# A change to a kernel

A Trainium2 kernel in raw Bass. Each change is traced through the code before it is run; then its result is given, and at the end why.

## The inputs

The reference program's inputs, by name, type and shape:

~~~text
x: float32 [4, 256, 256]
fside_BxS2xS2_0: float32 [4, 256, 256]
ctx_1024: float32 [4, 256, 128]
mask_BxS2_bf1: bool [4, 256]
L0_ffn_w1: float32 [704, 256]
L0_ffn_w2: float32 [704, 256]
L0_ffn_w3: float32 [256, 704]
L1_xattn_Wq: float32 [256, 2048]
L1_xattn_Wk: float32 [128, 1024]
L1_xattn_Wv: float32 [128, 1024]
L1_xattn_Wo: float32 [2048, 256]
L1_ffn_router_weight: float32 [8, 256]
L1_ffn_sh_gate: float32 [1024, 256]
L1_ffn_sh_up: float32 [1024, 256]
L1_ffn_sh_down: float32 [256, 1024]
L1_ffn_r_gate: float32 [128, 256]
L1_ffn_r_up: float32 [128, 256]
L1_ffn_r_down: float32 [256, 128]
~~~

## The kernel

This version passes the check below. Parts that the changes do not touch are left out, as marked.

~~~python
from contextlib import ExitStack
import concourse.bass as bass
from concourse import mybir
F32 = mybir.dt.float32
F32R = mybir.dt.float32r
BF16 = mybir.dt.bfloat16
U8 = mybir.dt.uint8
ALU = mybir.AluOpType
ACT = mybir.ActivationFunctionType
AX = mybir.AxisListType
P = 128
NB, T, D = 4, 256, 256
NT, ND = T // P, D // P
I = 128
H, DH = 16, 128
PAIRS = H // 2
BIT = 704
BIT_FULL = BIT // P
BIT_REST = BIT - BIT_FULL * P
BIT_CHUNKS = BIT_FULL + 1
INTER, ROUTED = 1024, 128
FFN = INTER + ROUTED
FFN_CHUNKS = FFN // P
NR = 8
LN_EPS, Q_EPS, BIT_EPS = 1e-5, 1e-6, 1e-8
QMAX = 127.0
MAGIC = 1.5 * 2.0 ** 23
MASKED = 1e30
SCALE = float(DH) ** -0.5
LINKS = 29
# ... lines 31 to 36 stand in the diff
        def sb(name, shape, dt=F32, stack=ctx):
            return stack.enter_context(nc.sbuf_tensor(name, shape, dt))
        def sem(name):
            return ctx.enter_context(nc.semaphore(name))
        bank = {n: ctx.enter_context(nc.psum_tensor("bank_" + n, [P, 512], F32))
                for n in ("qa", "s0", "s1", "pt", "u", "o", "x0", "x1")}
        CHUNK_BANKS = (bank["s0"], bank["s1"], bank["pt"])
        NEXT_BANKS = (bank["x1"], bank["u"], bank["pt"])
        PREP_BANKS = (bank["qa"], bank["o"])
        with ExitStack() as raw:
            wq_raw = sb("wq_raw", [P, H, D], F32, raw)
            wo_raw = sb("wo_raw", [P, H, D], F32, raw)
            gate_raw = sb("gate_raw", [P, ND, FFN], F32, raw)
            up_raw = sb("up_raw", [P, ND, FFN], F32, raw)
            down_raw = sb("down_raw", [P, FFN_CHUNKS, D], F32, raw)
            xn_next = sb("xn_next", [P, H, D], F32, raw)[:, H - (NB - 1) * NT:H, :]
        a_lo = sb("a_lo", [P, H, ND, P], F32R)
        c_lo = sb("c_lo", [P, H, D], F32R)
        gate_lo = sb("gate_lo", [P, ND, FFN], F32R)
        up_lo = sb("up_lo", [P, ND, FFN], F32R)
        down_lo = sb("down_lo", [P, FFN_CHUNKS, D], F32R)
        c_hi = sb("c_hi", [P, H, D], F32R)
        a_hi = sb("a_hi", [P, H, ND, P], F32R)
        gate_hi = sb("gate_hi", [P, ND, FFN], F32R)
        up_hi = sb("up_hi", [P, ND, FFN], F32R)
# ... lines 62 to 72 left out
        mask8 = sb("mask8", [P, T], U8)
# ... lines 74 to 80 left out
        xt_hi = sb("xt_hi", [P, ND, T], F32R)
        xt_lo = sb("xt_lo", [P, ND, T], F32R)
# ... lines 83 to 135 left out
        S = {}
        for n in """consts x0_in x_in mask_in gu_in guT0_in guT_in cx_in w12_in w3_in wk_in wv_in router_in out_done
                    abs_done gamma_mm bit_q12 bit_r3 bit_q3 w12_ready w3_ready
                    prep_mm prep_hi prep_lo ffn_w_hi ffn_w_lo_pool ffn_w_lo_dve router_hi router_lo
# ... lines 140 to 143 left out
                    q_prod q_wscale q_hs q_tanh q_gu q_sigm q_act q_out q_x dve_self
                    bit_mm bit_sig bit_prod bit_hi bit_lo bit_y bit_x
                    ctx_hi ctx_lo mask_row
                    qa_mm qa_h qa_l s_mm s_min s_exp s_inv s_norm t_mm t_h t_l u_mm u_h u_l o_mm
                    att_x route_mm route_d route_sig route_w
                    ffn_mm ffn_sig ffn_prod ffn_hi ffn_lo ffn_lo_last ffn_y shared_x ffn_x""".split():
            S[n] = sem(n)
        for i in range(WQ_LOADS):
            for n in ("wq", "wo"):
                S[f"{n}{i}"] = sem(f"{n}{i}_in")
        for i in range(FFN_UNITS):
            S[f"ffn_w{i}"] = sem(f"ffn_w{i}_in")
        def f32(ap):
            return ap.bitcast(F32)
        def ffn_unit(u, tensors):
            which, half = u // 2, u % 2
            t = tensors[which]
            if which < 2:
                return t[:, half, :]
            n = FFN_CHUNKS * D // 2
            return t[:, :, :].rearrange("p c d -> p (c d)")[:, half * n:(half + 1) * n]
        block = ctx.enter_context(nc.Block())
        @block.sync
        def _(sp):
            def expert_weights(b):
                if not (isinstance(b, int) and b == 0):
                    sp.wait_ge(S["q_rounded"], 2 * b)
                    sp.wait_ge(S["ctx_lo"], b)
                sp.dma_start(gu[:, :, :], gu_in[b].rearrange("(o p) d -> p o d", p=P)).then_inc(S["gu_in"], 16)
                sp.dma_start(cx[:, :, :], ctx_in[b].rearrange("(o p) d -> p o d", p=P)).then_inc(S["cx_in"], 16)
                sp.dma_start(cxT[:, :], ctxT_in[b]).then_inc(S["cx_in"], 16)
                sp.dma_start(mask8[:, :], mask_in[b].partition_broadcast(P)).then_inc(S["mask_in"], 16)
            def turned_expert_weights(b, done):
                sp.dma_start(guT[:, b, :, :], guT_in[b].rearrange("(k p) o -> p k o", p=P)).then_inc(S[done], 16)
            def x_rows(dram, b):
                return dram[b].rearrange("(t p) d -> p t d", p=P)
            def store(b):
                sp.wait_ge(S["ffn_x"], b + 1)
                sp.dma_start(x_rows(out, b), x[:, b, :, :]).then_inc(S["out_done"], 16)
            sp.dma_start(x[:, 0, :, :], x_rows(x_in, 0)).then_inc(S["x0_in"], 16)
            turned_expert_weights(0, "guT0_in")
            expert_weights(0)
            def attention_weights(i):
                n = H // WQ_LOADS
                for name, raw, dram in (("wq", wq_raw, wqT_in), ("wo", wo_raw, wo_in)):
                    if i == 0:
                        kv, kv_in = (wkT, wkT_in) if name == "wq" else (wvT, wvT_in)
                        sp.dma_start(kv[:, :, :], kv_in.rearrange("(g p) d -> p g d", p=P)
                                     ).then_inc(S["wk_in" if name == "wq" else "wv_in"], 16)
                    sp.dma_start(raw[:, i * n:(i + 1) * n, :],
                                 dram[i * n * P:(i + 1) * n * P].rearrange("(h p) d -> p h d", p=P)
                                 ).then_inc(S[f"{name}{i}"], 16)
            attention_weights(0)
            for b in range(1, NB):
                sp.dma_start(x[:, b, :, :], x_rows(x_in, b)).then_inc(S["x_in"], 16)
            sp.dma_start(w12_raw[:, :, :], w12T_in.rearrange("(k p) n -> p k n", p=P)).then_inc(S["w12_in"], 16)
            attention_weights(1)
            sp.dma_start(w3_raw[:, 0:BIT_FULL, :], w3T_in[0:BIT_FULL * P].rearrange("(c p) d -> p c d", p=P)
                         ).then_inc(S["w3_in"], 16)
            sp.dma_start(w3_raw[0:BIT_REST, BIT_FULL, :], w3T_in[BIT_FULL * P:BIT]).then_inc(S["w3_in"], 16)
# ... lines 204 to 207 left out
            sp.dma_start(router_raw[:, :, :], routerT_in.rearrange("(k p) n -> p k n", p=P)
                         ).then_inc(S["router_in"], 16)
            for u in range(FFN_UNITS):
# ... lines 211 to 214 left out
                sp.dma_start(ffn_unit(u, RAW), src).then_inc(S[f"ffn_w{u}"], 16)
            with sp.Fori(0, NB - 1) as b:
# ... lines 217 to 219 left out
            sp.wait_ge(S["out_done"], 16 * NB)
        @block.tensor
        def _(pe):
# ... lines 223 to 285 left out
            def q_piece(n, b):
                if n == 0:
                    q_spread(b, 0)
                elif n == 1:
                    q_turn_rounded(b, 0)
                elif n == 2:
                    q_product(b, 0)
                elif n == 3:
                    q_turn_act(b)
                elif n == 4:
                    q_spread(b, 1)
                elif n == 5:
                    q_turn_rounded(b, 1)
                elif n == 6:
                    q_product(b, 1)
            def bit_up(b, c):
# ... lines 302 to 312 left out
                for at, col in sides:
                    for k in range(ND):
                        w = w12[:, k, col:col + P]
                        last = split_mm(dst[:, at:at + T], w, None, xt_hi[:, k, :], xt_lo[:, k, :], first, k == ND - 1)
# ... lines 317 to 344 left out
            def queries(b, h):
                p = h // 2
                if h % 2 == 0 and p >= 1:
                    pe.wait_ge(S["qa_l"], PAIRS * b + p)
                dst = bank["qa"][:, (h % 2) * T:(h % 2 + 1) * T]
                for k in range(ND):
                    last = split_mm(dst, a_hi[:, h, k, :], a_lo[:, h, k, :], xt_hi[:, k, :], xt_lo[:, k, :],
                                    k == 0, k == ND - 1)
                if h % 2 == 1:
                    last.then_inc(S["qa_mm"], 1)
# ... lines 355 to 389 left out
            def attention(b, beside=None):
                for h in range(H):
                    turn_probs(b, h)
                    if h + 4 < H:
                        queries(b, h + 4)
# ... lines 395 to 416 left out
                if c >= 3:
                    pe.wait_ge(S["ffn_prod"], FFN_CHUNKS * b + c - 2)
                dst = CHUNK_BANKS[c % 3]
                first = True
                for at, w_hi, w_lo in ((0, gate_hi, gate_lo), (T, up_hi, up_lo)):
                    for k in range(ND):
                        cols = slice(c * P, (c + 1) * P)
                        last = split_mm(dst[:, at:at + T], w_hi[:, k, cols], w_lo[:, k, cols], yt_hi[:, k, :],
                                        yt_lo[:, k, :], first, k == ND - 1)
                        first = False
                last.then_inc(S["ffn_mm"], 1)
            def ffn_down(b, c):
                pe.wait_ge(S["ffn_hi"], FFN_CHUNKS * b + c + 1)
                routed = c == FFN_CHUNKS - 1
                if routed:
                    pe.wait_ge(S["ffn_lo_last"], b + 1)
                else:
                    pe.wait_ge(S["ffn_lo"], (FFN_CHUNKS - 1) * b + c + 1)
                dst = bank["o"] if routed else bank["u"]
                for t in range(NT):
                    cols = slice(t * P, (t + 1) * P)
                    last = split_mm(dst[:, t * D:(t + 1) * D], act_hi[:, c % 3, cols], act_lo[:, c % 3, cols],
                                    down_hi[:, c, :], down_lo[:, c, :], t == 0 and (c == 0 or routed),
                                    c >= FFN_CHUNKS - 2)
                last.then_inc(S["ffn_y"], 1)
# ... lines 442 to 449 stand in the diff
            def ffn_layer(b, last):
                route(b)
                for c in range(FFN_CHUNKS + 2):
                    if not last and c in (1, 2):
                        pe.wait_ge(S["bit_prod"], BIT_CHUNKS * (b + 1) + 4 + c)
                    if 1 <= c < FFN_CHUNKS:
                        ffn_up(b, c)
                    if c == 2 and not last:
                        pe.wait_ge(S["bit_x"], b + 2)
                    if not last and c == 2:
                        att_turn(b + 1)
                    if c >= 2:
                        ffn_down(b, c - 2)
                    if not last and c == 5:
                        pe.wait_ge(S["lna_hi"], b + 2)
                        pe.wait_ge(S["lna_lo"], b + 2)
                        queries(b + 1, 0)
                        queries(b + 1, 1)
                    if not last and c == 7:
                        pe.wait_ge(S["ffn_prod"], FFN_CHUNKS * b + FFN_CHUNKS - 2)
                        pe.wait_ge(S["ctx_lo"], b + 2)
                        scores(b + 1, 0)
                    if not last and c == 8:
                        pe.wait_ge(S["ffn_prod"], FFN_CHUNKS * b + FFN_CHUNKS - 1)
                        scores(b + 1, 1)
                        queries(b + 1, 2)
                        queries(b + 1, 3)
# ... lines 477 to 523 left out
            q_piece(2, 0)
            prep_unit(4)
            prep_unit(5)
            q_piece(3, 0)
            pe.wait_ge(S["abs_done"], 4)
            pe.matmul(bank["u"][:, 0:4], ones[:, :], gsum[:, :], start=True, stop=True).then_inc(S["gamma_mm"], 1)
            prep_unit(6)
            q_piece(4, 0)
            prep_unit(7)
            q_piece(5, 0)
            q_piece(6, 0)
            prep_unit(8)
            q_turn_next()
            prep_unit(9)
            bit_turn(0)
            prep_unit(10)
            pe.wait_ge(S["w12_ready"], 2)
            def beside_bit(c):
                if c < 3:
                    prep_unit(11 + c)
                if c == 1:
                    pe.wait_ge(S["next_read"], 1)
            bit_layer(0, beside_bit)
            prep_unit(14)
            prep_unit(15)
# ... lines 549 to 560 stand in the diff
        @block.scalar
        def _(act):
            def split_hi(dst, src, done, scale=1.0):
                act.activation(dst, src, ACT.Copy, scale=scale).then_inc(done, 1)
            def ln_hi(b, kind, dst):
                act.wait_ge(S[kind + "_t"], b + 1)
                split_hi(dst[:, :, :].rearrange("p k t -> p (k t)"), bank["x0"][:, :], S[kind + "_hi"])
            def q_tanh(b):
                act.wait_ge(S["q_hs"], b + 1)
                act.activation(qw[:, 0:NT, 0:I], hs[:, :, 0:I], ACT.Tanh, scale=0.5).then_inc(S["q_tanh"], 1)
            def q_bf(b, s):
                act.wait_ge(S["q_turned"], 2 * b + s + 1)
                act.activation(qT[:, 0:2, :].rearrange("p a n -> p (a n)"), bank["x0"][:, :], ACT.Copy,
                               bias=-MAGIC).then_inc(S["q_bf"], 1)
            def q_wscale(b, s):
                act.wait_ge(S["q_prod"], 2 * b + s + 1)
                act.copy(wscale[:, :], bank["x1"][:, 0:D]).then_inc(S["q_wscale"], 1)
            def ctx_split_hi(b):
                act.wait_ge(S["cx_in"], 32 * (b + 1))
                act.copy(cx_hi[:, :, :], cx[:, :, :])
                act.copy(cxT_hi[:, :], cxT[:, :]).then_inc(S["ctx_hi"], 1)
            def queries_hi(b, p):
                act.wait_ge(S["qa_mm"], PAIRS * b + p + 1)
                split_hi(qa_hi[:, p % 2, :], bank["qa"][:, :], S["qa_h"])
            def exps(b, h, between=None):
                act.wait_ge(S["s_min"], H * b + h + 1)
                for t in range(NT):
                    row = prob[:, h % 2, t, :]
                    last = act.activation(row, row, ACT.Exp, scale=-1.0, bias=row_min[:, h % 2, t:t + 1],
                                          accum_out=row_sum[:, h % 2, t:t + 1])
                    if t == 0 and between is not None:
                        between()
                last.then_inc(S["s_exp"], 1)
            def probs_hi(b, h):
                act.wait_ge(S["t_mm"], H * b + h + 1)
                split_hi(pt_hi[:, :, :].rearrange("p s t -> p (s t)"), bank["pt"][:, :], S["t_h"])
            def mix_hi(b, h):
                act.wait_ge(S["u_mm"], H * b + h + 1)
                split_hi(ut_hi[:, :], bank["u"][:, 0:T], S["u_h"])
            MIX_AMID = (11, 12, 13)
            def attention(b, last):
                for h in range(H):
                    if h >= 1 and h - 1 not in MIX_AMID:
                        mix_hi(b, h - 1)
                    if not last and h == 12:
                        q_bf(b + 1, 1)
# ... lines 607 to 612 stand in the diff
                        if h == 5:
                            q_bf(b + 1, 0)
                        if h == 6:
                            q_wscale(b + 1, 0)
                        if h == 12:
                            q_wscale(b + 1, 1)
                    if h + 2 < H:
                        exps(b, h + 2, (lambda: mix_hi(b, h)) if h in MIX_AMID else None)
                    if not last:
                        if h == 6:
                            q_tanh(b + 1)
            def bit_sig(b, c):
                act.wait_ge(S["bit_mm"], BIT_CHUNKS * b + c + 1)
                src = CHUNK_BANKS[c % 3]
                if c < BIT_FULL:
                    act.activation(sig[:, c % 3, :], src[:, 0:T], ACT.Tanh, scale=0.5).then_inc(S["bit_sig"], 1)
                else:
                    act.activation(sig[BIT_REST:P, c % 3, :], src[0:BIT_REST, 0:T], ACT.Tanh, scale=0.5
                                   ).then_inc(S["bit_sig"], 1)
            def bit_high(b, c):
                act.wait_ge(S["bit_prod"], BIT_CHUNKS * b + c + 1)
                rows = P if c < BIT_FULL else BIT_REST
                act.copy(act_hi[0:rows, c % 3, :], act_raw[0:rows, c % 3, :]).then_inc(S["bit_hi"], 1)
            def ffn_high(b, c):
                act.wait_ge(S["ffn_prod"], FFN_CHUNKS * b + c + 1)
# ... lines 638 to 642 left out
            def batch(b, last):
                attention(b, last)
                mix_hi(b, H - 1)
                if not last:
                    for c in range(BIT_CHUNKS):
                        bit_sig(b + 1, c)
                        if c == 4:
                            ln_hi(b, "lnf", yt_hi)
                        bit_high(b + 1, c)
                else:
                    ln_hi(b, "lnf", yt_hi)
                for c in range(FFN_CHUNKS):
                    ffn_sig(b, c)
                    if not last and c == 8:
                        exps(b + 1, 0)
                    ffn_high(b, c)
                    if c == 1:
                        act.wait_ge(S["route_d"], b + 1)
                        act.activation(top_w[:, :, :], top_d[:, :, :], ACT.Tanh, scale=0.5).then_inc(S["route_sig"], 1)
                    if not last:
                        if c == 2:
                            ctx_split_hi(b + 1)
                        if c == 3:
                            ln_hi(b + 1, "lna", xt_hi)
                        if c == 5:
# ... lines 668 to 674 stand in the diff
                       c_hi[:, 2 * (k // 2):2 * (k // 2) + 2, :].rearrange("p h d -> p (h d)"))
                split_hi(dst, PREP_BANKS[k % 2][:, :], S["prep_hi"], scale=-SCALE if k % 2 == 0 else 1.0)
            def ffn_weights_hi(u):
                act.wait_ge(S[f"ffn_w{u}"], 16)
                act.copy(ffn_unit(u, HI), ffn_unit(u, RAW)
                         ).then_inc(S["ffn_w_hi"], 1)
            def magnitudes(w, raw, k):
                act.activation(w, raw, ACT.Abs, accum_out=gsum[0:w.shape[0], k:k + 1]).then_inc(S["abs_done"], 1)
            act.wait_ge(S["consts"], 2)
            prep_hi(0)
            prep_hi(1)
            prep_hi(2)
            prep_hi(3)
            q_bf(0, 0)
            act.wait_ge(S["w12_in"], 16)
            magnitudes(w12[:, :, 0:BIT], w12_raw[:, :, 0:BIT], 0)
            q_wscale(0, 0)
            q_tanh(0)
            magnitudes(w12[:, :, BIT:2 * BIT], w12_raw[:, :, BIT:2 * BIT], 1)
            act.wait_ge(S["w3_in"], 32)
            magnitudes(w3[:, 0:BIT_FULL, :], w3_raw[:, 0:BIT_FULL, :], 2)
            magnitudes(w3[0:BIT_REST, BIT_FULL, :], w3_raw[0:BIT_REST, BIT_FULL, :], 3)
            prep_hi(4)
            prep_hi(5)
            prep_hi(6)
            prep_hi(7)
            q_bf(0, 1)
            q_wscale(0, 1)
            prep_hi(8)
            act.wait_ge(S["bit_q12"], 1)
            for j in range(2):
                act.activation(w12[:, :, j * BIT:(j + 1) * BIT], w12_raw[:, :, j * BIT:(j + 1) * BIT], ACT.Copy,
                               bias=-MAGIC).then_inc(S["w12_ready"], 1)
                if j == 0:
                    prep_hi(9)
            ln_hi(0, "lnb", xt_hi)
            act.wait_ge(S["bit_q3"], 1)
            act.activation(w3[:, 0:BIT_FULL, :], w3_raw[:, 0:BIT_FULL, :], ACT.Copy, scale=0.5, bias=-0.5 * MAGIC
                           ).then_inc(S["w3_ready"], 1)
            act.activation(w3[0:BIT_REST, BIT_FULL, :], w3_raw[0:BIT_REST, BIT_FULL, :], ACT.Copy,
                           scale=0.5, bias=-0.5 * MAGIC).then_inc(S["w3_ready"], 1)
            prep_hi(10)
            act.wait_ge(S["w3_ready"], 2)
            for c in range(BIT_CHUNKS):
                bit_sig(0, c)
# ... lines 720 to 739 stand in the diff
            batch(NB - 1, True)
        @block.gpsimd
        def _(pool):
            def power(b, kind):
                pool.wait_ge(S[kind + "_ve"], b + 1)
                pool.tensor_tensor(ln_rstd[:, :], ln_ve[:, :], half_exp[:, 1, 0, :], ALU.pow
                                   ).then_inc(S[kind + "_pow"], 1)
            def q_roots(b0, b1):
                for sign in range(2):
                    last = pool.tensor_tensor(root0[:, sign, b0:b1, :], ratio0[:, sign, b0:b1, :],
                                              half_exp[:, sign, b0:b1, :], ALU.pow)
                last.then_inc(S["q_roots"], 1)
            def lnq_power(b0, b1):
                pool.wait_ge(S["lnq_ve"], 1 if b0 == 0 else 2)
                pool.tensor_tensor(lnq_rstd[:, b0:b1, :], lnq_rstd[:, b0:b1, :], half_exp[:, 1, b0:b1, :], ALU.pow
                                   ).then_inc(S["lnq_pow"], 1)
            def q_spread_diagonals(b, s):
                if s == 0:
                    pool.wait_ge(S["q_sis"], b + 1)
                    columns = [sis[:, i, k:k + 1] for i in range(2) for k in range(ND)]
                else:
                    pool.wait_ge(S["q_ratio"], b + 1)
                    pool.tensor_tensor(sis[:, :, 0], ratio1[:, :], half_exp[:, :, 0, 0], ALU.pow
                                       ).then_inc(S["q_root"], 1)
                    pool.wait_ge(S["q_root"], b + 1)
# ... lines 765 to 811 left out
            def batch(b, last):
# ... lines 813 to 841 left out
                if not last:
                    for c in range(2, BIT_CHUNKS):
                        bit_low(b + 1, c)
                    power(b + 1, "lna")
# ... lines 846 to 864 left out
            q_gate_up(0)
            q_act(0)
            lnq_power(1, NB)
            pool.wait_ge(S["lnq_pow"], 2)
            pool.wait_ge(S["x_in"], 16 * (NB - 1))
            pool.nop(nofuse=True)
            for b in range(1, NB):
                for t in range(NT):
                    last = pool.tensor_scalar(xn_next[:, (b - 1) * NT + t, :], x[:, b, t, :], lnq_mv[:, b, t, 0:1],
                                              lnq_rstd[:, b, t:t + 1], ALU.subtract, ALU.mult)
                if b == 1:
                    q_spread_diagonals(0, 1)
                if b == 2:
                    q_round(0, 1, 0)
                    q_round(0, 1, 1)
                    q_scale_diagonals(0, 1)
            last.then_inc(S["next_xn"], 1)
            q_residual(0)
            power(0, "lnb")
            def ffn_weights_lo(u):
                pool.wait_ge(S["ffn_w_hi"], u + 1)
                pool.tensor_tensor(ffn_unit(u, LO), ffn_unit(u, RAW), f32(ffn_unit(u, HI)), ALU.subtract
                                   ).then_inc(S["ffn_w_lo_pool"], 1)
            for c in range(BIT_CHUNKS):
                bit_low(0, c)
# ... lines 890 to 898 stand in the diff
        @block.vector
        def _(dve):
            links = {"base": 0, "n": 0}
            def link(ins):
                links["n"] += 1
                ins.then_inc(S["dve_self"], 1)
                dve.wait_ge(S["dve_self"], links["base"] + links["n"])
            def hold():
                dve.nop(nofuse=True)
            def ln_stats_of(b, kind):
                if kind == "lnb":
                    dve.wait_ge(S["q_x"], b + 1)
                hold()
                for t in range(NT):
                    last = dve.bn_stats(ln_stats[:, t, :], x[:, b, t, :])
                link(last)
                hold()
                for t in range(NT):
                    last = dve.bn_aggr(ln_mv[:, t, :], ln_stats[:, t, :])
                link(last)
                dve.tensor_scalar(ln_ve[:, :], ln_mv[:, :, 1], LN_EPS, None, ALU.add).then_inc(S[kind + "_ve"], 1)
            def ln_apply(b, kind):
                dve.wait_ge(S[kind + "_pow"], b + 1)
                for t in range(NT):
                    last = dve.tensor_scalar(xn[:, t, :], x[:, b, t, :], ln_mv[:, t, 0:1], ln_rstd[:, t:t + 1],
                                             ALU.subtract, ALU.mult)
                last.then_inc(S[kind + "_xn"], 1)
            def ln_lo(b, kind, hi, lo):
                dve.wait_ge(S[kind + "_hi"], b + 1)
                dve.tensor_tensor(lo[:, :, :].rearrange("p k t -> p (k t)"), bank["x0"][:, :],
                                  f32(hi[:, :, :].rearrange("p k t -> p (k t)")), ALU.subtract
                                  ).then_inc(S[kind + "_lo"], 1)
# ... lines 931 to 1036 left out
            def ctx_split_lo(b):
                dve.wait_ge(S["ctx_hi"], b + 1)
                dve.tensor_tensor(cx_lo[:, :, :], cx[:, :, :], f32(cx_hi[:, :, :]), ALU.subtract)
                dve.tensor_tensor(cxT_lo[:, :], cxT[:, :], f32(cxT_hi[:, :]), ALU.subtract).then_inc(S["ctx_lo"], 1)
            def mask_row(b):
                dve.wait_ge(S["mask_in"], 16 * (b + 1))
                dve.tensor_reduce(valid_b[:, :], mask8[:, :], AX.X, ALU.max)
                dve.tensor_scalar(masked[:, :], mask8[:, :], -MASKED, MASKED, ALU.mult, ALU.add
                                  ).then_inc(S["mask_row"], 1)
            def queries_lo(b, p):
                dve.wait_ge(S["qa_h"], PAIRS * b + p + 1)
                dve.tensor_tensor(qa_lo[:, p % 2, :], bank["qa"][:, :], f32(qa_hi[:, p % 2, :]), ALU.subtract
                                  ).then_inc(S["qa_l"], 1)
            def row_minima(b, h):
                if h == 0:
                    dve.wait_ge(S["mask_row"], b + 1)
                dve.wait_ge(S["s_mm"], H * b + h + 1)
                hold()
                src = bank["s0"] if h % 2 == 0 else bank["s1"]
                for t in range(NT):
                    last = dve.tensor_tensor_reduce(out=prob[:, h % 2, t, :], in0=src[:, t * T:(t + 1) * T],
                                                    in1=masked[:, :], scale=1.0, scalar=3.0e38, op0=ALU.add,
                                                    op1=ALU.min, accum_out=row_min[:, h % 2, t:t + 1])
                last.then_inc(S["s_min"], 1)
            def row_inverses(b, h):
                dve.wait_ge(S["s_exp"], H * b + h + 1)
                dve.reciprocal(row_inv[:, h % 2, :], row_sum[:, h % 2, :]).then_inc(S["s_inv"], 1)
            def probs_lo(b, h):
                dve.wait_ge(S["t_h"], H * b + h + 1)
                dve.tensor_tensor(pt_lo[:, :, :].rearrange("p s t -> p (s t)"), bank["pt"][:, :],
                                  f32(pt_hi[:, :, :].rearrange("p s t -> p (s t)")), ALU.subtract
                                  ).then_inc(S["t_l"], 1)
            def mix_lo(b, h):
                dve.wait_ge(S["u_h"], H * b + h + 1)
                dve.tensor_tensor(ut_lo[:, :], bank["u"][:, 0:T], f32(ut_hi[:, :]), ALU.subtract
                                  ).then_inc(S["u_l"], 1)
            def attention(b, before, beside):
                for h in range(H):
# ... lines 1075 to 1083 stand in the diff
                        queries_lo(b, (h + 3) // 2)
                    beside(h)
            def ffn_act(b, c):
                n = FFN_CHUNKS * b + c + 1
                dve.wait_ge(S["ffn_sig"], n)
                src, r = CHUNK_BANKS[c % 3], c % 3
                link(dve.scalar_tensor_tensor(out=sig[:, r, :], in0=sig[:, r, :], scalar=1.0, in1=src[:, 0:T],
                                              op0=ALU.add, op1=ALU.mult))
                dve.scalar_tensor_tensor(out=act_raw[:, r, :], in0=sig[:, r, :], scalar=0.5, in1=src[:, T:2 * T],
                                         op0=ALU.mult, op1=ALU.mult).then_inc(S["ffn_prod"], 1)
            def route_top(b):
                dve.wait_ge(S["route_mm"], b + 1)
                hold()
                for t in range(NT):
                    last = dve.max(top8[:, t, :], bank["x1"][:, t * NR:(t + 1) * NR])
                link(last)
                dve.tensor_tensor(top_d[:, :, 0:1], top8[:, :, 0:1], top8[:, :, 1:2], ALU.subtract)
                dve.tensor_tensor(top_d[:, :, 1:2], top8[:, :, 1:2], top8[:, :, 0:1], ALU.subtract
                                  ).then_inc(S["route_d"], 1)
            def route_sum(b):
# ... lines 1104 to 1112 stand in the diff
                    last = dve.scalar_tensor_tensor(out=x[:, b, t, :], in0=bank["o"][:, t * D:(t + 1) * D],
                                                    scalar=comb[:, t:t + 1], in1=x[:, b, t, :],
                                                    op0=ALU.mult, op1=ALU.add)
                last.then_inc(S["ffn_x"], 1)
            def batch(b, last):
                nxt = b + 1
                def beside(h):
                    if last:
                        return
                    if h == 0:
                        lnq_apply(nxt, xn).then_inc(S["lnq_xn"], 1)
                    elif h == 1:
                        q_scaled_w(nxt, 0)
                    elif h == 2:
                        q_scaled_x(nxt, 0)
                        q_rowmax(nxt, 0, slice(2, 4))
                    elif h == 3:
                        q_rowmax(nxt, 0, slice(0, 2))
                        q_scales(nxt, 0)
                    elif h == 4:
                        q_ctx_amax(nxt)
                    elif h == 5:
                        q_bf_w(nxt)
                    elif h == 6:
                        q_dequant(nxt, 0).then_inc(S["q_hs"], 1)
                    elif h == 8:
                        q_ratio1(nxt)
                    elif h == 10:
# ... lines 1141 to 1144 left out
                    elif h == 12:
                        q_dequant(nxt, 1).then_inc(S["q_out"], 1)
                    elif h == 13:
                        ln_stats_of(nxt, "lnb")
                    elif h == 14:
                        ln_apply(nxt, "lnb")
                    elif h == 15:
                        ln_lo(nxt, "lnb", xt_hi, xt_lo)
                def before(h):
# ... lines 1154 to 1157 left out
                    elif h == 7:
# ... lines 1159 to 1175 left out
                ln_lo(b, "lnf", yt_hi, yt_lo)
                if not last:
                    bit_act(nxt, 5)
                    bit_residual(nxt)
                    ln_stats_of(nxt, "lna")
                ffn_act(b, 0)
                if not last:
                    ln_apply(nxt, "lna")
                route_top(b)
                for c in range(1, FFN_CHUNKS):
                    ffn_act(b, c)
                    if c == 2:
                        route_sum(b)
                    if not last:
                        if c == 3:
                            ln_lo(nxt, "lna", xt_hi, xt_lo)
                            ctx_split_lo(nxt)
                        if c == 4:
                            mask_row(nxt)
                        if c == 5:
                            queries_lo(nxt, 0)
                        if c == 7:
                            row_minima(nxt, 0)
                if not last:
                    row_inverses(nxt, 0)
                dve.wait_ge(S["ffn_hi"], FFN_CHUNKS * (b + 1))
# ... lines 1202 to 1211 stand in the diff
                lo, hi = ((t[:, 2 * p:2 * p + 2, :, :].rearrange("p h s c -> p (h s c)") for t in (a_lo, a_hi))
                          if k % 2 == 0 else
                          (t[:, 2 * p:2 * p + 2, :].rearrange("p h d -> p (h d)") for t in (c_lo, c_hi)))
                dve.scalar_tensor_tensor(out=lo, in0=PREP_BANKS[k % 2][:, :], scalar=-SCALE if k % 2 == 0 else 1.0,
                                         in1=f32(hi), op0=ALU.mult, op1=ALU.subtract).then_inc(S["prep_lo"], 1)
            def ternary_scales():
                dve.wait_ge(S["gamma_mm"], 1)
                link(dve.tensor_scalar(gam[:, :], bank["u"][:, 0:4], 1.0 / (BIT * D), None, ALU.mult))
                link(dve.tensor_tensor(gam[:, 2:3], gam[:, 2:3], gam[:, 3:4], ALU.add))
                link(dve.tensor_scalar(gam[:, 0:3], gam[:, 0:3], BIT_EPS, None, ALU.add))
                link(dve.reciprocal(gam[:, 0:3], gam[:, 0:3]))
            def ternary(part):
                lo, hi = MAGIC - 1.0, MAGIC + 1.0
                if part == 0:
                    for j in range(2):
                        w = w12_raw[:, :, j * BIT:(j + 1) * BIT]
                        last = dve.tensor_scalar(w, w, gam[:, j:j + 1], MAGIC, ALU.mult, ALU.add)
                    link(last)
                elif part == 1:
                    dve.tensor_scalar(w12_raw[:, :, :], w12_raw[:, :, :], hi, lo, ALU.min, ALU.max
                                      ).then_inc(S["bit_q12"], 1)
                else:
                    main, rest = w3_raw[:, 0:BIT_FULL, :], w3_raw[0:BIT_REST, BIT_FULL, :]
                    dve.tensor_scalar(main, main, gam[:, 2:3], MAGIC, ALU.mult, ALU.add)
                    link(dve.tensor_scalar(rest, rest, gam[0:BIT_REST, 2:3], MAGIC, ALU.mult, ALU.add))
# ... lines 1237 to 1274 left out
            q_dequant(0, 1).then_inc(S["q_out"], 1)
            ln_stats_of(0, "lnb")
            prep_lo(8)
            ln_apply(0, "lnb")
            ternary(2)
            ln_lo(0, "lnb", xt_hi, xt_lo)
            prep_lo(9)
            dve.wait_ge(S["next_turned"], 1)
            for b in range(1, NB):
                last = q_amax0_x(b, NEXT_BANKS[b - 1])
            last.then_inc(S["next_read"], 1)
            prep_lo(10)
            def ffn_weights_lo(u):
                dve.wait_ge(S["ffn_w_hi"], u + 1)
                dve.tensor_tensor(ffn_unit(u, LO), ffn_unit(u, RAW), f32(ffn_unit(u, HI)), ALU.subtract
                                  ).then_inc(S["ffn_w_lo_dve"], 1)
            for c in range(BIT_CHUNKS):
                bit_act(0, c)
                if c < 3:
                    prep_lo(11 + c)
                elif c < 5:
                    if c == 3:
                        dve.wait_ge(S["guT_in"], 16 * (NB - 1))
                    q_amax0_w(c - 2)
            bit_residual(0)
            ln_stats_of(0, "lna")
# ... lines 1301 to 1320 stand in the diff
            with dve.Fori(0, NB - 1) as b:
                links["base"], links["n"] = b * LINKS + start, 0
                batch(b, False)
                assert links["n"] == LINKS, links["n"]
            links["base"], links["n"] = start + (NB - 1) * LINKS, 0
            batch(NB - 1, True)
def kernel(**inputs):
    import numpy as np
    import concourse.bacc as bacc
    from concourse.bass_utils import run_bass_kernel_spmd
    def t(a):
        return np.ascontiguousarray(np.swapaxes(np.asarray(a), -1, -2))
    w1T, w2T = t(inputs["L0_ffn_w1"]), t(inputs["L0_ffn_w2"])
    full = BIT_FULL * P
    layout = {
        "x": inputs["x"],
        "gu": inputs["fside_BxS2xS2_0"],
        "guT": t(inputs["fside_BxS2xS2_0"]),
        "ctx": inputs["ctx_1024"],
        "ctxT": t(inputs["ctx_1024"]),
        "mask": np.asarray(inputs["mask_BxS2_bf1"]).view(np.uint8),
        "w12T": np.concatenate([w1T, w2T[:, full:], w2T[:, :full]], axis=1),
        "w3T": t(inputs["L0_ffn_w3"]),
        "wqT": t(inputs["L1_xattn_Wq"]),
        "wkT": t(inputs["L1_xattn_Wk"]),
# ... lines 1346 to 1362 left out
~~~

## The check

Each version is built for the chip and then run in the instruction-level simulator with its race detector on. The run must end, and the outputs must be finite and agree with the reference within bounds. A version can fail by a data race, a semaphore race, a deadlock, NaN or inf, wrong values, a read of memory that it has not written, or a refusal by the build. The simulator fills memory that was never written with NaN and refuses most reads of bytes that still belong to an earlier tile. The race detector takes semaphore waits and drains, with what follows from them, as order. Queue order serves between TensorE's matmuls and transposes, except in the row-tile case below; on another engine it does not order a compute instruction's write after an earlier compute instruction's read, whatever the distance. It also counts as data races, when nothing orders them, two engines on one PSUM bank and 32-partition quadrant, reads included; two matmuls from different row tiles of one tiling mode into one bank and quadrant; and two Pool instructions in which different Q7 cores both read or both write the same 16 partitions, the cores being counted from each operand's start partition. A wait on an engine's compute instruction covers its earlier compute instructions. Most reads of SBUF or PSUM bytes last written under another tensor's name are refused, padding included.

## Change 1, to the kernel above

~~~diff
--- before.py
+++ after.py
@@ -31,6 +31,7 @@
 ATT_UNITS = 2 * PAIRS
 WQ_LOADS = 4
 FFN_UNITS = 6
+FFN_LO_POOL, FFN_LO_DVE = (1, 3), (0, 2, 4, 5)
 def build(nc, x_in, gu_in, guT_in, ctx_in, ctxT_in, mask_in, w12T_in, w3T_in, wqT_in, wkT_in,
           wvT_in, wo_in, routerT_in, gateT_in, upT_in, downT_in, out):
     with ExitStack() as ctx:
@@ -442,8 +443,8 @@
             def ffn_begin(b, last=False):
                 pe.wait_ge(S["lnf_hi"], b + 1)
                 pe.wait_ge(S["lnf_lo"], b + 1)
-                pe.wait_ge(S["ffn_w_lo_pool"], FFN_UNITS // 2)
-                pe.wait_ge(S["ffn_w_lo_dve"], FFN_UNITS // 2)
+                pe.wait_ge(S["ffn_w_lo_pool"], len(FFN_LO_POOL))
+                pe.wait_ge(S["ffn_w_lo_dve"], len(FFN_LO_DVE))
                 if not last:
                     pe.wait_ge(S["bit_prod"], BIT_CHUNKS * (b + 1) + 4)
                 ffn_up(b, 0)
@@ -549,12 +550,14 @@
             att_turn(0)
             pe.wait_ge(S["lna_hi"], 1)
             pe.wait_ge(S["lna_lo"], 1)
-            for h in range(4):
-                queries(0, h)
+            queries(0, 0)
+            queries(0, 1)
             pe.wait_ge(S["ctx_hi"], 1)
             pe.wait_ge(S["ctx_lo"], 1)
             scores(0, 0)
             scores(0, 1)
+            queries(0, 2)
+            queries(0, 3)
             with pe.Fori(0, NB - 1) as b:
                 batch(b, False)
             batch(NB - 1, True)
@@ -607,6 +610,8 @@
                     if not last and h == 15:
                         ln_hi(b + 1, "lnb", xt_hi)
                     probs_hi(b, h)
+                    if h == 0:
+                        exps(b, 1)
                     if h % 2 == 1 and h + 3 < H:
                         queries_hi(b, (h + 3) // 2)
                     if not last:
@@ -668,7 +673,6 @@
                             queries_hi(b + 1, 0)
                 if not last:
                     queries_hi(b + 1, 1)
-                    exps(b + 1, 1)
             def prep_hi(k):
                 act.wait_ge(S["prep_mm"], k + 1)
                 dst = (a_hi[:, 2 * (k // 2):2 * (k // 2) + 2, :, :].rearrange("p h s c -> p (h s c)") if k % 2 == 0 else
@@ -720,20 +724,19 @@
                 bit_high(0, c)
                 if c < 3:
                     prep_hi(11 + c)
-                elif c < 5:
-                    ffn_weights_hi(c - 3)
             prep_hi(14)
             prep_hi(15)
+            ctx_split_hi(0)
+            ln_hi(0, "lna", xt_hi)
             act.wait_ge(S["router_in"], 16)
             act.copy(router_hi[:, :, :], router_raw[:, :, :]).then_inc(S["router_hi"], 1)
-            ctx_split_hi(0)
-            ffn_weights_hi(2)
-            ln_hi(0, "lna", xt_hi)
+            for u in range(3):
+                ffn_weights_hi(u)
             queries_hi(0, 0)
+            ffn_weights_hi(3)
+            exps(0, 0)
             queries_hi(0, 1)
-            exps(0, 0)
-            exps(0, 1)
-            for u in range(3, FFN_UNITS):
+            for u in range(4, FFN_UNITS):
                 ffn_weights_hi(u)
             with act.Fori(0, NB - 1) as b:
                 batch(b, False)
@@ -890,9 +893,9 @@
             power(0, "lna")
             pool.wait_ge(S["q_ratio0"], 2)
             q_roots(1, NB)
+            for u in FFN_LO_POOL:
+                ffn_weights_lo(u)
             normalise(0, 0)
-            for u in range(0, FFN_UNITS // 2):
-                ffn_weights_lo(u)
             with pool.Fori(0, NB - 1) as b:
                 batch(b, False)
             batch(NB - 1, True)
@@ -1075,9 +1078,11 @@
                     before(h)
                     if h >= 1:
                         mix_lo(b, h - 1)
-                    if h + 1 < H:
+                    if 1 <= h < H - 1:
                         row_inverses(b, h + 1)
                     probs_lo(b, h)
+                    if h == 0:
+                        row_inverses(b, 1)
                     if h + 2 < H:
                         row_minima(b, h + 2)
                     if h % 2 == 1 and h + 3 < H:
@@ -1104,9 +1109,10 @@
                 dve.wait_ge(S["route_sig"], b + 1)
                 link(dve.tensor_scalar(top_w[:, :, :], top_w[:, :, :], 0.5, 0.5, ALU.mult, ALU.add))
                 link(dve.tensor_tensor(comb[:, :], top_w[:, :, 0], top_w[:, :, 1], ALU.add))
-            def ffn_residual(b):
+            def shared_residual(b):
                 dve.wait_ge(S["ffn_y"], FFN_CHUNKS * b + FFN_CHUNKS - 1)
                 add_bank(b, "u", "shared_x")
+            def routed_residual(b):
                 dve.wait_ge(S["ffn_y"], FFN_CHUNKS * (b + 1))
                 dve.wait_ge(S["shared_x"], b + 1)
                 for t in range(NT):
@@ -1202,10 +1208,12 @@
                 r = (FFN_CHUNKS - 1) % 3
                 dve.tensor_tensor(act_lo[:, r, :], act_raw[:, r, :], f32(act_hi[:, r, :]), ALU.subtract
                                   ).then_inc(S["ffn_lo_last"], 1)
+                shared_residual(b)
                 if not last:
                     queries_lo(nxt, 1)
+                routed_residual(b)
+                if not last:
                     row_minima(nxt, 1)
-                ffn_residual(b)
             def prep_lo(k):
                 dve.wait_ge(S["prep_hi"], k + 1)
                 p = k // 2
@@ -1301,20 +1309,21 @@
             prep_lo(14)
             ln_apply(0, "lna")
             prep_lo(15)
+            ln_lo(0, "lna", xt_hi, xt_lo)
+            ctx_split_lo(0)
             link(q_amax0_w(3))
             q_ratio0(1, NB)
             mask_row(0)
-            ctx_split_lo(0)
+            ffn_weights_lo(0)
+            queries_lo(0, 0)
             dve.wait_ge(S["router_hi"], 1)
             dve.tensor_tensor(router_lo[:, :, :], router_raw[:, :, :], f32(router_hi[:, :, :]), ALU.subtract
                               ).then_inc(S["router_lo"], 1)
-            ln_lo(0, "lna", xt_hi, xt_lo)
-            queries_lo(0, 0)
+            row_minima(0, 0)
+            row_inverses(0, 0)
             queries_lo(0, 1)
-            row_minima(0, 0)
             row_minima(0, 1)
-            row_inverses(0, 0)
-            for u in range(FFN_UNITS // 2, FFN_UNITS):
+            for u in FFN_LO_DVE[1:]:
                 ffn_weights_lo(u)
             dve.wait_ge(S["q_roots"], 2)
             start = links["n"]
~~~

### Trace

1. Hunks in order.
- Constants: `FFN_LO_POOL = (1, 3)` and `FFN_LO_DVE = (0, 2, 4, 5)`.
- `ffn_begin`: waits become 2 on `ffn_w_lo_pool` and 4 on `ffn_w_lo_dve`, from 3 and 3.
- PE prologue: queries 2 and 3 (bank qa) move behind scores 0 and 1 (banks s0, s1).
- ACT attention: `exps(b, 1)` runs after `probs_hi(b, 0)`; it leaves the batch tail.
- ACT prologue: reordered splits; `exps(0, 1)` is dropped there.
- Pool: units 1 and 3 precede `normalise(0, 0)`.
- DVE attention: `row_inverses(b, 1)` follows `probs_lo(b, 0)`.
- DVE residual: split into shared (bank u) and routed (bank o); the tail is reordered.
- DVE prologue: reordered.

2. Are all six low halves written once and counted? Pool writes 1 and 3, giving 2. DVE writes unit 0 explicitly, then `FFN_LO_DVE[1:]` = 2, 4, 5, giving 4. The union is 0..5, and PE waits for exactly 2 and 4. Both semaphores rise only there, so neither wait can be met early.

3. The raw tensors leave their stack before `a_lo` is allocated. By size, `wq_raw` (16384 B) lies under `a_lo`, `wo_raw` under `c_lo`, and gate, up and down raw (9216 B each) under their `_lo` tensors. Thus unit u's low write replaces raw unit u in place. Could it destroy raw data another engine still needs? ACT's high copy is the other reader, and both helpers have `wait_ge(S["ffn_w_hi"], u + 1)`. ACT issues units 0,1,2 then 3 then 4,5, so the count matches the unit. Halves `[:, half, :]` and the 1152-element halves of down are disjoint, so Pool and DVE never share bytes. ACT itself waited for `ffn_w{u}` at 16, which makes the load visible through the chain.

4. Head counts of exp. Old order of `s_exp`: (b,0), (b,1), (b,2). New order: `exps(b+1, 0)` at c = 8, then at h = 0 `exps(b, 1)` after `probs_hi`, then `exps(b, 2)`. For b = 0 the prologue gives 1, h = 0 gives 2 and 3. For b = 3 the statement is unconditional, so the last batch has its head 1 also. Total per batch remains 16.

5. `row_inverses`: the prologue or tail does head 0; h = 0 does head 1; `1 <= h < H - 1` covers h = 1..14, heads 2..15. There are 16 per batch, in order. `row_inverses(b, 1)` waits `s_exp` 16b + 2, which ACT supplies after `probs_hi(b, 0)`, before anything that waits on that DVE step.

6. Does a cycle arise at h = 0? `probs_hi(b, 0)` needs `t_mm` 16b + 1, hence PE `turn_probs(b, 0)`, hence head 0 normalised. Head 0 needs `row_inverses(b, 0)`, already done before the loop or in the previous tail. `probs_lo(b, 0)` needs `t_h`, then head 1 exp needs `s_min` 16b + 2, raised by `row_minima(b, 1)` earlier in DVE order. No printed dependency needs head 1 before head 0's turn. Pool's attention lines and DVE's `before(0)` are left out, so only printed edges can be counted; none returns.

7. Overwrites of `prob`, `row_min`, `row_sum` in slot 1. `row_minima(b, 3)` at h = 1 follows `row_inverses(b, 1)` and its `s_exp` wait, so ACT has read `row_min[:, 1]`; `probs_lo(b, 1)` with `t_h` and `t_mm` shows PE has read `prob[:, 1]`. `row_minima(b, 2)` at h = 0 follows `probs_lo(b, 0)` likewise for slot 0. `exps(b, 1)` writes `row_sum[:, 1]` only after `s_min` from `row_minima(b, 1)`, which DVE runs after the previous batch's head-15 inverse. That inverse's completion is covered, since a wait on an engine's compute instruction covers its earlier compute ones.

8. PE prologue: `queries(0, 0)` writes bank qa, which `prep_unit(14)` used. DVE runs `prep_lo(14)`, `prep_lo(15)`, then `ln_lo(0, "lna")`; ACT runs `prep_hi(14)`, `prep_hi(15)`, then `ln_hi`. PE waits `lna_hi` 1 and `lna_lo` 1, so both readers are finished, and the last `a_hi`/`a_lo` are written. `queries(0, 2)` has p = 1 and waits `qa_l` 1, from `queries_lo(0, 0)`; so bank qa is free.

9. Banks s0 and s1 were bit-layer banks. Are they still being read at scores(0, 0)? `ln_lo` follows `bit_residual(0)` and all `bit_act` on DVE; `ln_hi` follows all `bit_sig` on ACT. The same waits close this too. The body of `scores` is left out.

10. Prologue deadlock walk.
- ACT: `ctx_split_hi`, `ln_hi`, router, high 0–2, `queries_hi(0,0)`, high 3, `exps(0,0)`, `queries_hi(0,1)`, high 4, 5.
- DVE: `ln_lo`, `ctx_split_lo`, `q_ratio0`, `mask_row`, low 0, `queries_lo(0,0)`, router low, `row_minima(0,0)`, `row_inverses(0,0)`, `queries_lo(0,1)`, `row_minima(0,1)`, low 2, 4, 5.

`ln_lo` needs `lna_hi`, which needs PE's turn of `lna_xn`, given by `ln_apply` earlier. Low 0 needs high 0: available. `queries_lo(0,0)` needs `qa_h` 1, with PE released by `lna_lo`. `row_minima(0,0)` needs scores 0, after `ctx_lo`, and `mask_row`. The inverse needs `exps(0,0)`, which needs only `s_min` 1. `queries_lo(0,1)` needs `qa_h` 2, from PE queries 2 and 3 after scores 1. Pool waits `q_ratio0`, then high counts 2 and 4; ACT reaches 4 before `exps(0,0)` without Pool's help after `power(0, "lna")`. All advance.

11. DVE tail. `shared_residual(b)` waits `ffn_y` 9b + 8, from `ffn_down(b, 7)` at PE c = 9. By then PE has issued scores(b+1, 1) and queries 2, 3 at c = 8. Queries 2 waits `qa_l` 8(b+1)+1, given at DVE c = 5, so PE does not need the delayed `queries_lo(nxt, 1)`. `routed_residual` waits `ffn_y` 9(b+1); `ffn_lo_last` precedes it on DVE. Bank u is read while PE writes o: separate banks. `shared_x` still orders the x update, and neither function adds a visible link; `add_bank` is called as often as before, so LINKS remains 29.

12. Could PE overwrite u or o in the next attention before the residual? Both residual reads precede the next `probs_lo(b+1, 0)` on DVE; the exact PE wait is left out. The old order had the residual last of all, so reads now finish no later against `row_minima(nxt, 1)`. Could s1 be overwritten before that moved `row_minima`? `turn_probs(b+1, 1)` needs head 1's exp and inverse, which need that `s_min`; the printed order places head 3 beyond it, with the scores lines unseen.

13. New distances on DVE. `mask_row` precedes `row_minima(0,0)`, which waits `mask_row` and holds. `router_lo` waits `router_hi`. `link(q_amax0_w(3))` still stands directly before `q_ratio0`. Operands and engines of the moved calls are unchanged, so nothing new meets a build rule.

14. Weighing: no printed line gives a race, cycle or wrong count. The riskiest new access is the late `exps(b, 1)` on `prob[:, 1]`, closed by `act.wait_ge(S["s_min"], H * b + h + 1)` before and `row_inverses(b, 1)` after. Residual risk lies in the unseen Pool and PE attention lines. The expectation is a pass.

Verdict before the run: it passes the check (chance of passing: 83 in 100).

### Result

The version failed with a data race.

~~~text
RaceCondition: Single-core race (core 0)
WRITE(mask8) without proper synchronization with prior op READ(mask8) which is DVE instruction #120, but this WRITE is only synchronized with DVE instructions through #112. The current op is SDMA packets on HWDGE queue of SP (qSPDynamicHW) engines 0,1,2,3,4,5,6,7,8,9,10,11,12,13,14,15 (#35 on engine 0).
Prior Instruction I-3367 : DVE TensorScalarPtr out=[dt.float32@masked_set:[[256, 128], [1, 256]]] in=[dt.uint8@mask8_set:[[256, 128], [1, 256]], -1000000000000000000000000000000, 1000000000000000000000000000000] op0=AluOpType.mult reverse0=False op1=AluOpType.add reverse1=False apply_transpose=False is_tensor_scalar_addr=False is_scalar_tensor_tensor=False is_tensor_tensor_scan=False negate_second_output=False  update:S[mask_row]++1
Current Instruction I-108 :  SP DMACopy out=[dt.uint8@mask8_set:[[256, 128], [1, 256]], R64[SP_bcreg0_lo:SP_bcreg0_hi]] in=[dt.uint8@in_mask_set:R[SP_tmp_106][[0, 128], [1, 256]], R64[SP_bcreg0_lo:SP_bcreg0_hi]] queue=qSPDynamicHW mode=Copy oob_is_err=True cce_op=AluOpType.bypass single_packet=False ant_dge_precooked=True  update:S[mask_in]+=16
~~~

## Trying a fix

SP's DMA into `mask8` (I-108) overwrites bytes read by DVE instruction #120, the `tensor_scalar` of `mask_row(0)` (I-3367, `S[mask_row]++1`). The DMA is ordered only after DVE #112. `expert_weights(b)` waits for `q_rounded` at 2b and `ctx_lo` at b, never for the mask's reader. `ctx_lo` used to cover it, because `mask_row(0)` preceded `ctx_split_lo(0)`. The change's line `ctx_split_lo(0)`, now above `link(q_amax0_w(3))`, raises `ctx_lo` before the mask is read. A repair must put both mask reads before the reload: `mask_row` at b says so, and covers the earlier `tensor_reduce`. Swapping the calls would serve the prologue, but `batch` has the same order, c = 3 before c = 4; the wait guards both and keeps the early split.

~~~diff
--- before.py
+++ after.py
@@ -171,4 +171,5 @@
                     sp.wait_ge(S["q_rounded"], 2 * b)
                     sp.wait_ge(S["ctx_lo"], b)
+                    sp.wait_ge(S["mask_row"], b)
                 sp.dma_start(gu[:, :, :], gu_in[b].rearrange("(o p) d -> p o d", p=P)).then_inc(S["gu_in"], 16)
                 sp.dma_start(cx[:, :, :], ctx_in[b].rearrange("(o p) d -> p o d", p=P)).then_inc(S["cx_in"], 16)
~~~

`mask_row(b - 1)` raises the count to b, so the reload for batch b follows both reads of the old mask. It also restores order after the DVE work before `mask_row(0)`. DVE reaches that call without batch 1's data, and in `batch` only `ffn_act(b, 4)` lies between the split and the mask, so no printed cycle arises. `LINKS` is untouched. The remaining risk is a second race hidden by this one, in the omitted Pool or PE attention lines. Chance of passing: 85 in 100.

The patched version passed the check.

The run confirms that the `mask8` race is gone and that it hid no second failure; the patched version was not run on a chip. The patch cures the fault. The loads of `gu`, `cx` and `cxT` now wait for `mask_row` too, which they do not need; in the kernel above, `ctx_lo` already put batch 1's loads behind `mask_row(0)`. The reason given against the swap does not hold: the kernel above has the same order in `batch`, `ctx_split_lo(nxt)` before `mask_row(nxt)`, and passes. There `store(b)` waits for `ffn_x` at b + 1, which the DVE raises after `mask_row(b + 1)`, so a load that SP issues after that store is covered. Where the loop calls the two stands in lines 217 to 219, which are left out, so this cover is inferred. A swap in the prologue alone would have restored the cover that `ctx_lo` gave; it was not run. The forecast's "without batch 1's data" is false: `mask_row(0)` follows the wait for `guT_in` at `16 * (NB - 1)`. It needs nothing that `expert_weights(1)` loads.

## Why change 1 failed

The rule is the check's: a wait on an engine's compute instruction covers its earlier compute instructions, not its later ones. Before the change, `ctx_lo` protected batch 0's mask only through its place in the DVE's order.

A chip is exposed too: its engines are ordered only by semaphores, as the Trainium skill's architecture page states. Batch 0 could be masked with batch 1's mask. Whether the load wins in time is not run.

The trace in hindsight. Step 13 is where the fault was passed over: "`mask_row` precedes `row_minima(0,0)`, which waits `mask_row` and holds." It followed `mask_row(0)` only to its consumer and never asked who next overwrites `mask8`. Step 10 listed the new order, `ctx_split_lo` before `mask_row`, but treated it purely as a deadlock question. No step visited `expert_weights`.

The assumption was that a read stays protected after a reorder when its own inputs are ready. The SP's waits in `expert_weights` and the moved call are both printed, so the loss of cover by `ctx_lo` was visible before the run; the SP loop's own lines are left out. Step 14 therefore wrongly says that no printed line gives a race, and names the wrong access as the riskiest. Step 13 is also false where it says that the engines of the moved calls are unchanged: the low halves of units 0 and 2 go from Pool to DVE, and that of unit 3 from DVE to Pool. The reported race does not involve them, and the patched version passes with them so divided. The counts in steps 2, 4 and 5 hold on recount.

To carry over. When a change moves an instruction whose semaphore increment another queue waits for, list the reads and writes that used to stand before it on that engine and now stand behind it, and check that the next access elsewhere that conflicts with each is still ordered after it. For a load into a reused buffer whose readers are compute instructions of one engine, a wait on the increment of its last reader, or of a later compute instruction on that reader's engine, gives that order.
